# A change to a kernel

A Trainium2 kernel in raw Bass. Each change is traced through the code before it is run; then its result is given, and at the end why.

## The inputs

From the reference program:

~~~python
kernel_name = 'mk_gnn_preln_d1_gnn_r64_6fc7b8'
_drawn_inputs = setup_inputs
def setup_inputs(seed: int=0):
    np.random.seed(seed)
    _w = jnp.asarray
    def _rec_inputs():
        import jax
        import jax.numpy as jnp
        _gk = jax.random.key(seed)
        x = -0.0003713 + 1 * jax.random.normal(jax.random.fold_in(_gk, 1), (100000, 256), jnp.float32)
        src = jax.random.randint(jax.random.fold_in(_gk, 2), (25000,), 0, 100000, jnp.int32)
        dst = jax.random.randint(jax.random.fold_in(_gk, 3), (25000,), 0, 100000, jnp.int32)
        _o = jnp.argsort(dst, stable=True)
        src = src[_o]
        dst = dst[_o]
        return (x, src, dst)
    x, src, dst = _rec_inputs()
    def _L0_gnn_setup():
        import jax, jax.numpy as jnp
        import numpy as np
        N = 50000
        E = 12500
        F = 256
        H = 4
        D = 64
        HD = H * D
        key = jax.random.key(seed)
        ks = jax.random.split(key, 16)
        s = 0.05
        inp = {'feat': jax.random.normal(ks[0], (N, F), jnp.float32), 'src': jax.random.randint(ks[1], (E,), 0, N, dtype=jnp.int32), 'dst': jax.random.randint(ks[2], (E,), 0, N, dtype=jnp.int32), 'Wq': jax.random.normal(ks[3], (F, HD), jnp.float32) * s, 'bq': jnp.zeros((HD,), jnp.float32), 'Wk': jax.random.normal(ks[4], (F, HD), jnp.float32) * s, 'bk': jnp.zeros((HD,), jnp.float32), 'Wv': jax.random.normal(ks[5], (F, HD), jnp.float32) * s, 'bv': jnp.zeros((HD,), jnp.float32), 'Wskip': jax.random.normal(ks[6], (F, HD), jnp.float32) * s, 'bskip': jnp.zeros((HD,), jnp.float32), 'Wg': jax.random.normal(ks[7], (3 * HD, 1), jnp.float32) * s, 'bg': jnp.zeros((1,), jnp.float32), 'ln_scale': jnp.ones((HD,), jnp.float32), 'ln_bias': jnp.zeros((HD,), jnp.float32), 'prelu_alpha': jnp.asarray(0.25, jnp.float32)}
        return inp
    _L0_gnn_all = _L0_gnn_setup()
    _L0_gnn_in = {k: v for k, v in _L0_gnn_all.items() if k in ('Wq', 'bq', 'Wk', 'bk', 'Wv', 'bv', 'Wskip', 'bskip', 'Wg', 'bg', 'ln_scale', 'ln_bias', 'prelu_alpha')}
    del _L0_gnn_all
    return {'x': x, 'src': src, 'dst': dst, 'L0_gnn_Wq': _L0_gnn_in['Wq'], 'L0_gnn_bq': _L0_gnn_in['bq'], 'L0_gnn_Wk': _L0_gnn_in['Wk'], 'L0_gnn_bk': _L0_gnn_in['bk'], 'L0_gnn_Wv': _L0_gnn_in['Wv'], 'L0_gnn_bv': _L0_gnn_in['bv'], 'L0_gnn_Wskip': _L0_gnn_in['Wskip'], 'L0_gnn_bskip': _L0_gnn_in['bskip'], 'L0_gnn_Wg': _L0_gnn_in['Wg'], 'L0_gnn_bg': _L0_gnn_in['bg'], 'L0_gnn_ln_scale': _L0_gnn_in['ln_scale'], 'L0_gnn_ln_bias': _L0_gnn_in['ln_bias'], 'L0_gnn_prelu_alpha': _L0_gnn_in['prelu_alpha']}
def setup_inputs(seed=0):
    import zlib
    import numpy as np
    out = dict(_drawn_inputs(seed))
    spreads = {'L0_gnn_bq': (0.0, 0.8),
     'L0_gnn_bk': (0.0, 0.8),
     'L0_gnn_bv': (0.0, 0.273),
     'L0_gnn_bskip': (0.0, 0.1),
     'L0_gnn_ln_scale': (1.0, 0.2),
     'L0_gnn_ln_bias': (0.0, 0.1)}
    factors = {'L0_gnn_Wq': 8.0, 'L0_gnn_Wk': 8.0}
    for name, (base, spread) in spreads.items():
        noise = np.random.default_rng([zlib.crc32(name.encode()), seed]).standard_normal(out[name].shape)
        drawn = base * np.exp(spread * noise) if base else spread * noise
        out[name] = jnp.asarray(drawn.astype(out[name].dtype))
    for name, factor in factors.items():
        out[name] = (out[name] * factor).astype(out[name].dtype)
    return out
~~~

## The kernel

This version passes the check below. Parts that the changes do not touch are left out, as marked.

~~~python
import concourse.bass as bass
from concourse import mybir
from contextlib import ExitStack
def gnn_layer(nc, x, src, dst, w_q, b_q, w_k, b_k, w_v, b_v, w_skip, b_skip, w_gate, b_gate,
              ln_scale, ln_bias, prelu_alpha, out):
    fp32 = mybir.dt.float32
    bf16 = mybir.dt.bfloat16
    i32 = mybir.dt.int32
    ALU = mybir.AluOpType
    ACT = mybir.ActivationFunctionType
    AX = mybir.AxisListType
    P = 128
    N, F = x.shape
    C = F // P
    EPS = 1e-5
    R = 4
    ROWS = P * R
    BLOCKS = -(-N // ROWS)
    XS = 8
    US = 4
    AHEAD = 5
    FIRST_SLOT = BLOCKS % XS
    MAIN = (BLOCKS - 1 - AHEAD) // XS
    E = src.shape[0]
    H = 4
    D = F // H
    V = D + 2
    T = -(-E // P)
    G = -(-T // R)
    TP = G * R
    HALF = TP // 2
    SCORE_SCALE = float(D) ** -0.5
    BIG = 1e30
    SKIP_ROW = float(1 << 20)
    META = 2 * R + R * H
    EU = 8
    EMAIN = (G - 2) // EU
    WB = dict(q=0, k=F, v=2 * F, s=2 * F + H * (D + 1), d=2 * F + H * (D + 1) + F + 1)
    BW = WB['d'] + F + 1
    def block_rows(tensor, k, j=None):
        if isinstance(k, int) and k == BLOCKS - 1:
            return tensor[N - ROWS:N, :].rearrange("(p r) f -> p (r f)", r=R)
        blocks = tensor[0:(BLOCKS - 1) * ROWS, :].rearrange("(n p r) f -> n p (r f)", p=P, r=R)
        if isinstance(k, int):
            return blocks[k, :, :]
        return blocks[bass.ds(k, 1), :, :].rearrange("n p m -> p (n m)")
    ctx = ExitStack()
    with ctx:
        def sb(name, shape, dt=fp32):
            return ctx.enter_context(nc.sbuf_tensor(name, shape, dt))
        def ps(name, shape, dt=fp32):
            return ctx.enter_context(nc.psum_tensor(name, shape, dt))
        def sem(name):
            return ctx.enter_context(nc.semaphore(name))
        wskip_sb = sb("wskip_sb", [P, C, F + 1])
        wq_sb = sb("wq_sb", [P, C, F])
        wk_sb = sb("wk_sb", [P, C, F])
        wv_sb = sb("wv_sb", [P, C, H, D + 1])
        bq_bc = sb("bq_bc", [P, F])
        bk_bc = sb("bk_bc", [P, F])
        bv_bc = sb("bv_bc", [P, F])
        g23_bc = sb("g23_bc", [P, F])
        negalpha_bc = sb("negalpha_bc", [P, 1])
        last_row = sb("last_row", [P, P])
        wd_sb = sb("wd_sb", [P, C, F + 1])
        gate_rows = sb("gate_rows", [P, 3, F])
        g13_bc = sb("g13_bc", [P, F])
# ... lines 68 to 70 left out
        alpha_bc = sb("alpha_bc", [P, 1])
        bgate_bc = sb("bgate_bc", [P, 1])
        ident = sb("ident", [P, P])
        ones3 = sb("ones3", [3, P], bf16)
# ... lines 75 to 77 left out
        bias3 = sb("bias3", [3, BW], bf16)
        nhalf = sb("nhalf", [P, 2 * R])
        ones4 = sb("ones4", [P, R])
        eps4 = sb("eps4", [P, 2 * R])
        xt = sb("xt", [P, XS, R * F])
        xn = sb("xn", [P, 2, R * F])
        hT = sb("hT", [P, 2, R * C * P])
        wy = sb("wy", [P, 2, R, F + 1])
        ut = sb("ut", [P, US, R * F])
        pos = sb("pos", [P, 2, R * F])
        neg = sb("neg", [P, 2, R * F])
# ... lines 89 to 119 left out
        vals = sb("vals", [P, R, H * V])
# ... lines 121 to 133 left out
        mmv = sb("mmv", [P, R, 2])
        mrstd = sb("mrstd", [P, R])
        xstats = sb("xstats", [P, 2, R, 6])
        xmv = sb("xmv", [P, 2, R, 2])
        var_scale = sb("var_scale", [P, R])
        xrstd = sb("xrstd", [P, 2, R])
        pool_mark = sb("pool_mark", [P, 2, EU])
        wait_mark = sb("wait_mark", [P, 1])
        sq_scr = sb("sq_scr", [P, R, F])
        ssq = sb("ssq", [P, 2, R])
        egate = sb("egate", [P, 2, R])
        root_eps = sb("root_eps", [P, 1])
        xbias = sb("xbias", [P, 2, R])
        gate2 = sb("gate2", [P, 2, R])
        yscale = sb("yscale", [P, 2, R])
        hT_ps = ps("hT_ps", [P, 2, 512])
        y_ps = ps("y_ps", [P, R, 512])
        agg_ps = ps("agg_ps", [P, 512])
        carry_ps = ps("carry_ps", [P, 512])
        ehT_ps = hT_ps[:, 0, :]
        qk_ps = y_ps[:, 0, :]
        v_ps = y_ps[:, 1, 0:H * (D + 1)]
        sk_ps = y_ps[:, 2, 0:F + 1]
# ... lines 157 to 162 left out
        ident_ready = sem("ident_ready")
        setup_step = sem("setup_step")
        setup_done = sem("setup_done")
        x_loaded = [sem(f"x_loaded{s}") for s in range(XS)]
        u_stored = [sem(f"u_stored{s}") for s in range(US)]
        xstats_ready = sem("xstats_ready")
        xmv_ready = sem("xmv_ready")
        xvar_ready = sem("xvar_ready")
        xrow_ready = sem("xrow_ready")
        xrstd_ready = sem("xrstd_ready")
        xbias_ready = sem("xbias_ready")
        e_xbias_ready = sem("e_xbias_ready")
        xn_ready = sem("xn_ready")
        hTps_ready = sem("hTps_ready")
        hT_ready = sem("hT_ready")
        y_ready = sem("y_ready")
        ysq_ready = sem("ysq_ready")
        egate_ready = sem("egate_ready")
        yscaled = sem("yscaled")
        gate_var_ready = sem("gate_var_ready")
        yscale_ready = sem("yscale_ready")
        u_ready = sem("u_ready")
        pos_ready = sem("pos_ready")
        neg_ready = sem("neg_ready")
        row_ready = sem("row_ready")
        NLOAD = 9 + 4 * C
# ... lines 189 to 195 left out
        e_qk_ps_ready = sem("e_qk_ps_ready")
        e_vsk_ps_ready = sem("e_vsk_ps_ready")
# ... lines 198 to 242 left out
        def steady(engine, step, first, last):
            for k in range(first, XS):
                step(k, k)
            with engine.Fori(1, MAIN) as i:
                loop_turn[0] = i
                for j in range(XS):
                    step(i * XS + j, j)
            for k in range(MAIN * XS, last):
                step(k, k % XS)
        def live(k, shift):
            return not isinstance(k, int) or 0 <= k + shift < BLOCKS
        def turns(k, j, n, shift):
            if isinstance(k, int):
                return (k + shift) // n
            return loop_turn[0] * (XS // n) + (j + shift) // n
        @block.sync
        def _(sp):
            for k in range(2):
                sp.dma_start(xt[:, k, :], block_rows(x, k)).then_inc(x_loaded[k], 16)
            sp.dma_start(gate_rows[:, :, :], w_gate.rearrange("(o a f) c -> o (a f c)", o=1, a=3).to_broadcast([P, 3 * F])).then_inc(loaded, 16)
            for c in range(C):
                for w_sb, w in ((wskip_sb[:, c, 0:F], w_skip), (wq_sb[:, c, :], w_q), (wk_sb[:, c, :], w_k)):
                    sp.dma_start(w_sb, w[c * P:(c + 1) * P, :]).then_inc(loaded, 16)
                sp.dma_start(wv_sb[:, c, :, 0:D], w_v[c * P:(c + 1) * P, :].rearrange("p (h d) -> p h d", h=H)).then_inc(loaded, 16)
            for row, vec, n in ((bskip_bc, b_skip, F), (bq_bc, b_q, F), (bk_bc, b_k, F), (bv_bc, b_v, F), (lns_bc, ln_scale, F), (lnb_bc, ln_bias, F),
                                (alpha_bc, prelu_alpha, 1), (bgate_bc, b_gate, 1)):
                sp.dma_start(row[:, 0:n], vec.rearrange("(o f) -> o f", o=1).to_broadcast([P, n])).then_inc(loaded, 16)
            def step(k, j):
                if live(k, AHEAD):
                    if not isinstance(k, int) or k + AHEAD >= XS:
                        sp.wait_ge(pos_ready, k + AHEAD - XS + 1)
                    s = (j + AHEAD) % XS
                    sp.dma_start(xt[:, s, :], block_rows(x, k + AHEAD)).then_inc(x_loaded[s], 16)
                if live(k, -3):
                    sp.wait_ge(row_ready, k - 2)
                    if isinstance(k, int) and k - 3 == BLOCKS - 1:
                        for s in range(US):
                            sp.wait_ge(u_stored[s], 16 * ((BLOCKS - 1) // US + (s < (BLOCKS - 1) % US)))
                    s = (j - 3) % US
                    sp.dma_start(block_rows(out, k - 3), ut[:, s, :]).then_inc(u_stored[s], 16)
            sp.wait_ge(table_step, 1)
            full = E // (2 * P)
            for n, (vec, shift) in enumerate(((src, 0), (dst, 0), (dst, 1))):
                left = E - full * 2 * P - shift
                sp.dma_start(nat_i[0:full, n, :], vec[shift:shift + full * 2 * P].rearrange("(p m) -> p m", p=full)).then_inc(edges_loaded, 16)
                sp.dma_start(nat_i[full:full + 1, n, 0:left],
                             vec[full * 2 * P + shift:E].rearrange("(p m) -> p m", p=1)).then_inc(edges_loaded, 16)
            for k in range(2, AHEAD):
                sp.dma_start(xt[:, k, :], block_rows(x, k)).then_inc(x_loaded[k], 16)
            steady(sp, step, 0, BLOCKS + 3)
            for s in range(US):
                sp.wait_ge(u_stored[s], 16 * (BLOCKS // US + (s < BLOCKS % US)))
            sp.sem_inc(dense_written, 1)
        def e_steady(engine, step, first, last):
            for g in range(first, EU):
                step(g, g)
            with engine.Fori(1, EMAIN) as i:
                loop_turn[0] = i
                for j in range(EU):
                    step(i * EU + j, j)
            for g in range(EMAIN * EU, last):
                step(g, g % EU)
        def e_live(g, shift):
            return not isinstance(g, int) or 0 <= g + shift < G
        def e_past(g, shift):
            return not isinstance(g, int) or g + shift >= 0
# ... lines 309 to 313 left out
        def _(pool):
            nc.gpsimd.memset(ones3[:, :], 1.0).then_inc(ident_ready, 1)
            nc.gpsimd.memset(nhalf[:, :], -0.5).then_inc(ident_ready, 1)
            nc.gpsimd.memset(var_scale[:, 0:R - 1], 1.0).then_inc(ident_ready, 1)
            nc.gpsimd.memset(var_scale[:, R - 1:R], 1.0 / F).then_inc(ident_ready, 1)
            nc.gpsimd.memset(root_eps[:, :], EPS ** 0.5).then_inc(ident_ready, 1)
            nc.gpsimd.memset(ones4[:, :], 1.0).then_inc(ident_ready, 1)
            nc.gpsimd.memset(eps4[:, :], EPS).then_inc(ident_ready, 1)
            nc.gpsimd.memset(ident[:, :], 0.0).then_inc(ident_ready, 1)
            nc.gpsimd.memset(last_row[:, :], 0.0).then_inc(ident_ready, 1)
            nc.gpsimd.memset(nat_i[:, 0, :], 0).then_inc(ident_ready, 1)
            nc.gpsimd.memset(nat_i[:, 1, :], N).then_inc(ident_ready, 1)
            nc.gpsimd.memset(nat_i[:, 2, :], N + 1).then_inc(ident_ready, 1)
            pool.wait_ge(ident_ready, 12)
            nc.gpsimd.affine_select(out=ident[:, :], in_=ident[:, :], compare_op=ALU.not_equal, fill=1.0, base=0,
                                    pattern=[[-1, P]], channel_multiplier=1).then_inc(ident_ready, 1)
            nc.gpsimd.affine_select(out=last_row[:, :], in_=last_row[:, :], compare_op=ALU.not_equal, fill=1.0, base=-(P - 1),
                                    pattern=[[0, P]], channel_multiplier=1).then_inc(ident_ready, 1)
            pool.wait_ge(ident_ready, 14)
            nc.gpsimd.memset(key_cols[:, 0:1], -1.0).then_inc(table_step, 1)
            last_node = pool.to_reg(N - 1)
            def x_rstd(k, b):
                if not isinstance(k, int) or k >= 2:
                    pool.wait_ge(xn_ready, k - 1)
                pool.wait_ge(xmv_ready, k + 1)
                pool.wait_ge(xrow_ready, 2 * k + 2)
                nc.gpsimd.tensor_tensor(xrstd[:, b, :], xmv[:, b, :, 1], var_scale[:, :], ALU.mult).then_inc(xvar_ready, 1)
                pool.wait_ge(xvar_ready, 2 * k + 1)
                nc.gpsimd.tensor_tensor(xrstd[:, b, :], xrstd[:, b, :], eps4[:, 0:R], ALU.add).then_inc(xvar_ready, 1)
                pool.wait_ge(xvar_ready, 2 * k + 2)
                nc.gpsimd.tensor_tensor(xrstd[:, b, :], xrstd[:, b, :], nhalf[:, 0:R], ALU.pow).then_inc(xrstd_ready, 1)
            def y_scale(k, b):
                pool.wait_ge(egate_ready, 2 * k + 2)
                nc.gpsimd.tensor_tensor(yscale[:, b, :], gate2[:, b, :], ssq[:, b, :], ALU.add).then_inc(gate_var_ready, 1)
                pool.wait_ge(gate_var_ready, k + 1)
                nc.gpsimd.tensor_tensor(yscale[:, b, :], yscale[:, b, :], nhalf[:, 0:R], ALU.pow).then_inc(yscale_ready, 1)
            def step(k, j):
                if live(k, -1):
                    y_scale(k - 1, (j - 1) % 2)
                if live(k, 3):
                    x_rstd(k + 3, (j + 1) % 2)
                if isinstance(k, int) and k == BLOCKS - 4:
                    gather_first(0, 0)
                if isinstance(k, int) and k == BLOCKS - 3:
                    gather_tiles(0, 0, R // 2, R)
                if isinstance(k, int) and k == BLOCKS - 2:
                    gather_first(1, 1)
                if isinstance(k, int) and k == BLOCKS - 1:
                    gather_tiles(1, 1, R // 2, R)
            def gather_first(g, j):
# ... lines 364 to 371 left out
                if e_past(g, -2):
                    pool.wait_ge(e_xn_ready, R * (g - 1))
                if e_past(g, -XS):
                    pool.wait_ge(e_pos_ready, g - XS + 1)
                else:
                    pool.wait_ge(pos_ready, BLOCKS - XS + g + 1)
                nc.gpsimd.tensor_tensor(pool_mark[:, 0, j % EU:j % EU + 1], ones4[:, 0:1], ones4[:, 0:1], ALU.add)
                gather_tiles(g, j, 0, R // 2)
            def gather_tiles(g, j, first, last):
                for r in range(first, last):
                    nc.gpsimd.indirect_dma_start(
                        out=xsrc[:, j % 2, r * F:(r + 1) * F], out_offset=None, in_=x[:, :],
                        in_offset=bass.IndirectOffsetOnAxis(ap=idx_b[:, j % EU, r:r + 1], axis=0),
                        bounds_check=last_node, oob_is_err=True).then_inc(src_loaded[j % 2], 16)
                    nc.gpsimd.indirect_dma_start(
                        out=xt[:, (j + FIRST_SLOT) % XS, r * F:(r + 1) * F], out_offset=None, in_=x[:, :],
                        in_offset=bass.IndirectOffsetOnAxis(ap=idx_b[:, j % EU, R + r:R + r + 1], axis=0),
                        bounds_check=last_node, oob_is_err=True).then_inc(dst_loaded[j % XS], 16)
            def edge_rstd(g, b):
                pool.wait_ge(e_mv_ready, g + 1)
                nc.gpsimd.tensor_tensor(erstd[:, b, :], emv[:, b, :, 1], eps4[:, :], ALU.add).then_inc(e_var_ready, 1)
                pool.wait_ge(e_var_ready, g + 1)
                nc.gpsimd.tensor_tensor(erstd[:, b, :], erstd[:, b, :], nhalf[:, :], ALU.pow).then_inc(e_rstd_ready, 1)
            x_rstd(0, 0)
            x_rstd(1, 1)
            x_rstd(2, 0)
            steady(pool, step, 0, BLOCKS + 2)
            def e_step(g, j):
                if e_live(g, 2):
# ... lines 401 to 426 left out
        def _(dve):
            setup_count = [0]
            def chain(ins):
                setup_count[0] += 1
                ins.then_inc(setup_step, 1)
                dve.wait_ge(setup_step, setup_count[0])
            def x_stats(k, j):
                b = j % 2
                dve.wait_ge(x_loaded[j % XS], 16 * (turns(k, j, XS, 0) + 1))
                for r in range(R - 1):
                    last = nc.vector.bn_stats(xstats[:, b, r, :], xt[:, j % XS, r * F:(r + 1) * F])
                last.then_inc(xstats_ready, 1)
                dve.wait_ge(xstats_ready, k + 1)
                nc.vector.memset(wait_mark[:, :], 0.0)
                for r in range(R - 1):
                    last = nc.vector.bn_aggr(xmv[:, b, r, :], xstats[:, b, r, :])
                last.then_inc(xmv_ready, 1)
            def x_bias(k, j):
                b = j % 2
                dve.wait_ge(xrstd_ready, k + 1)
                if not isinstance(k, int) or k >= 2:
                    dve.wait_ge(xn_ready, k - 1)
                nc.vector.scalar_tensor_tensor(out=xbias[:, b, :], in0=xmv[:, b, :, 0], scalar=-1.0, in1=xrstd[:, b, :],
                                               op0=ALU.mult, op1=ALU.mult).then_inc(xbias_ready, 1)
            def edge_stats(g, j):
                b = j % 2
# ... lines 453 to 469 left out
            def step(k, j):
                if live(k, 3):
                    x_stats(k + 3, j + 3)
                if live(k, 0):
                    for half in range(2):
                        dve.wait_ge(ysq_ready, 4 * k + 2 * half + 2)
                        sl = slice(2 * half, 2 * half + 2)
                        nc.vector.tensor_tensor(wy[:, j % 2, sl, :], y_ps[:, sl, 0:F + 1],
                                                lns_bc[:, None, :].to_broadcast([P, 2, F + 1]), ALU.mult).then_inc(yscaled, 1)
                if live(k, -3):
                    s = (j - 3) % US
                    dve.wait_ge(neg_ready, k - 2)
                    dve.wait_ge(pos_ready, k - 2)
                    nc.vector.scalar_tensor_tensor(out=ut[:, s, :], in0=neg[:, (j - 3) % 2, :], scalar=negalpha_bc[:, 0:1],
                                                   in1=pos[:, (j - 3) % 2, :], op0=ALU.mult, op1=ALU.add).then_inc(row_ready, 1)
                if live(k, 3):
                    x_bias(k + 3, j + 3)
                if live(k, -1):
                    s = (j - 1) % US
                    dve.wait_ge(yscale_ready, k)
                    dve.wait_ge(yscaled, 2 * k)
                    if not isinstance(k, int) or k - 1 >= US:
                        dve.wait_ge(u_stored[s], 16 * turns(k, j, US, -1))
                    for r in range(R):
                        last = nc.vector.scalar_tensor_tensor(out=ut[:, s, r * F:(r + 1) * F], in0=wy[:, (j - 1) % 2, r, 0:F],
                                                              scalar=yscale[:, (j - 1) % 2, r:r + 1], in1=lnb_bc[:, :],
                                                              op0=ALU.mult, op1=ALU.add)
                    last.then_inc(u_ready, 1)
                    dve.wait_ge(u_ready, k)
                    nc.vector.scalar_tensor_tensor(out=pos[:, (j - 1) % 2, :], in0=ut[:, s, :], scalar=0.0,
                                                   in1=xt[:, (j - 1) % XS, :], op0=ALU.max, op1=ALU.add).then_inc(pos_ready, 1)
                if isinstance(k, int) and k == BLOCKS:
                    edge_stats(0, 0)
                if isinstance(k, int) and k == BLOCKS + 1:
                    edge_bias(0, 0)
            def split_bias(lo, hi):
# ... lines 506 to 515 left out
                nc.vector.scalar_tensor_tensor(out=bias3[:, lo:hi], in0=part[:, 2, :], scalar=ident[0:3, 2:3],
                                               in1=sel, op0=ALU.mult, op1=ALU.add).then_inc(setup_done, 1)
            x_stats(0, 0)
            x_stats(1, 1)
            dve.wait_ge(loaded, 16 * NLOAD)
            dve.wait_ge(ident_ready, 14)
            chain(nc.vector.memset(lns_bc[:, F:F + 1], 1.0))
            chain(nc.vector.tensor_tensor(g13_bc[:, :], gate_rows[:, 0, :], gate_rows[:, 2, :], ALU.add))
            chain(nc.vector.tensor_tensor(g23_bc[:, :], gate_rows[:, 1, :], gate_rows[:, 2, :], ALU.subtract))
# ... lines 525 to 539 left out
            x_bias(1, 1)
            x_stats(2, 2)
            chain(nc.vector.tensor_scalar(negalpha_bc[:, :], alpha_bc[:, :], -1.0, None, ALU.mult))
            chain(nc.vector.memset(v_ring[:, :, :, 0], 1.0))
            chain(nc.vector.memset(seg_mask[:, :], 0.0))
            chain(nc.vector.memset(seg_maxT[:, :], 0.0))
            chain(nc.vector.memset(state[:, 1, R - 1, :], 0.0))
            chain(nc.vector.memset(maxes[:, 1, R - 1, :], 0.0))
            dve.wait_ge(edges_loaded, 16 * 6)
            SRC, DST, DSTROW, OUTROW, EQNEXT = range(5)
# ... lines 550 to 572 left out
            def column(n, h):
                return (agg_ps, carry_ps)[h][:, n * HALF:(n + 1) * HALF]
# ... lines 575 to 769 left out
            e_steady(dve, e_step, 0, G + 4)
        @block.scalar
        def _(act):
            act.wait_ge(ident_ready, 14)
            def x_norm(k, j):
                b = j % 2
                act.wait_ge(xbias_ready, k + 1)
                if not isinstance(k, int) or k >= 2:
                    act.wait_ge(hTps_ready, 2 * (k - 1))
                for r in range(R):
                    last = nc.scalar.activation(xn[:, b, r * F:(r + 1) * F], xt[:, j % XS, r * F:(r + 1) * F], ACT.Identity,
                                                bias=xbias[:, b, r:r + 1], scale=xrstd[:, b, r:r + 1])
                last.then_inc(xn_ready, 1)
            def row_stats(k, j):
                b, row = j % 2, xt[:, j % XS, (R - 1) * F:R * F]
                act.wait_ge(x_loaded[j % XS], 16 * (turns(k, j, XS, 0) + 1))
                nc.scalar.activation(vals[:, 2 * b, 0:F], row, ACT.Identity, scale=1.0 / F,
                                     accum_out=xmv[:, b, R - 1, 0:1]).then_inc(xrow_ready, 1)
                act.wait_ge(xrow_ready, 2 * k + 1)
                nc.scalar.activation(vals[:, 2 * b + 1, 0:F], row, ACT.Square, scale=-1.0, bias=xmv[:, b, R - 1, 0:1],
                                     accum_out=xmv[:, b, R - 1, 1:2]).then_inc(xrow_ready, 1)
            def relu_transposed(k, b):
                if not isinstance(k, int) or k >= 2:
                    act.wait_ge(y_ready, 2 * (k - 1))
                for half in range(2):
                    act.wait_ge(hTps_ready, 2 * k + half + 1)
                    nc.scalar.activation(hT[:, b, half * 512:(half + 1) * 512], hT_ps[:, half, :], ACT.Relu).then_inc(hT_ready, 1)
            def step(k, j):
                if live(k, 3):
                    row_stats(k + 3, j + 3)
                if live(k, -1):
                    b = (j - 1) % 2
                    act.wait_ge(yscaled, 2 * k)
                    nc.scalar.activation(egate[:, b, :], wy[:, b, :, F], ACT.Exp, scale=-1.0).then_inc(egate_ready, 1)
                    act.wait_ge(egate_ready, 2 * k - 1)
                    nc.scalar.activation(gate2[:, b, :], egate[:, b, :], ACT.Square, scale=EPS ** 0.5,
                                         bias=root_eps[:, 0:1]).then_inc(egate_ready, 1)
                if live(k, 1):
                    relu_transposed(k + 1, (j + 1) % 2)
                if live(k, 2):
                    x_norm(k + 2, j + 2)
                if live(k, 0):
                    for r in range(R):
                        if r == 0 and (not isinstance(k, int) or k >= 2):
                            act.wait_ge(gate_var_ready, k - 1)
                        if r % 2 == 0:
                            act.wait_ge(y_ready, 2 * k + r // 2 + 1)
                        nc.scalar.activation(sq_scr[:, r, :], y_ps[:, r, 0:F], ACT.Square, scale=F ** -0.5,
                                             accum_out=ssq[:, j % 2, r:r + 1]).then_inc(ysq_ready, 1)
                if live(k, -2):
                    act.wait_ge(u_ready, k - 1)
                    if not isinstance(k, int) or k >= 4:
                        act.wait_ge(row_ready, k - 3)
                    nc.scalar.activation(neg[:, j % 2, :], ut[:, (j - 2) % US, :], ACT.Relu, scale=-1.0).then_inc(neg_ready, 1)
            row_stats(0, 0)
            row_stats(1, 1)
            x_norm(0, 0)
            row_stats(2, 2)
            x_norm(1, 1)
            relu_transposed(0, 0)
            steady(act, step, 0, BLOCKS + 2)
# ... lines 831 to 904 left out
            e_steady(act, e_step, 0, G + 4)
        @block.tensor
        def _(pe):
            pe.wait_ge(ident_ready, 14)
            def transposes(k, b):
                pe.wait_ge(xn_ready, k + 1)
                for half in range(2):
                    if not isinstance(k, int) or k >= 1:
                        pe.wait_ge(hT_ready, 2 * (k - 1) + half + 1)
                    for q in range(4):
                        c = 4 * half + q
                        last = nc.tensor.transpose(hT_ps[:, half, q * P:(q + 1) * P], xn[:, b, c * P:(c + 1) * P], ident[:, :])
                    last.then_inc(hTps_ready, 1)
            def project(k, b):
                for r in range(R):
                    if r % 2 == 0:
                        pe.wait_ge(hT_ready, 2 * k + r // 2 + 1)
                        if not isinstance(k, int) or k >= 1:
                            pe.wait_ge(yscaled, 2 * (k - 1) + r // 2 + 1)
                    nc.tensor.matmul(y_ps[:, r, 0:F + 1], ones3[:, :], bias3[:, WB["d"]:WB["d"] + F + 1], start=True, stop=False)
                    for c in range(C):
                        last = nc.tensor.matmul(y_ps[:, r, 0:F + 1], hT[:, b, (C * r + c) * P:(C * r + c + 1) * P],
                                                wd_sb[:, c, :], start=False, stop=(c == C - 1))
                    if r % 2 == 1:
                        last.then_inc(y_ready, 1)
            def step(k, j):
                if live(k, 1):
                    transposes(k + 1, (j + 1) % 2)
                if live(k, 0):
                    project(k, j % 2)
# ... lines 935 to 955 left out
                        last = nc.tensor.transpose(ehT_ps[:, (side * C + c) * P:(side * C + c + 1) * P],
                                                   xn[:, side, (C * r + c) * P:(C * r + c + 1) * P], ident[:, :])
                last.then_inc(e_hTps_ready, 1)
            def project_edges(out_ps, side, r, weights, at, n):
                nc.tensor.matmul(out_ps, ones3[:, :], bias3[:, at:at + n], start=True, stop=False)
                for c in range(C):
                    last = nc.tensor.matmul(out_ps, hT[:, r % 2, (side * C + c) * P:(side * C + c + 1) * P], weights[c],
                                            start=False, stop=(c == C - 1))
                return last
            def score_rows(g, j):
                pe.wait_ge(e_score_ready, g + 1)
                pe.wait_ge(e_meta_ready, g + 1)
                if e_past(g, -1):
# ... lines 969 to 993 left out
            def e_step(g, j):
                for r in range(R):
                    t = g * R + r
                    if e_live(g, 0):
                        pe.wait_ge(e_hT_ready, t + 1)
                        if e_past(g, -1) or r >= 1:
                            pe.wait_ge(e_qk_copied, t)
                        project_edges(qk_ps[:, 0:F], 0, r, [wq_sb[:, c, :] for c in range(C)], WB['q'], F)
                        project_edges(qk_ps[:, F:2 * F], 1, r, [wk_sb[:, c, :] for c in range(C)], WB['k'], F).then_inc(e_qk_ps_ready, 1)
                        if r < R - 1:
                            edge_transposes(g, r + 1)
                        elif e_live(g, 1):
# ... lines 1006 to 1015 left out
                    if e_live(g, 0):
                        if e_past(g, -1) or r >= 1:
                            pe.wait_ge(e_vsk_copied, 2 * t)
                        project_edges(v_ps, 0, r, [wv_sb[:, c, :, :].rearrange("p h v -> p (h v)") for c in range(C)], WB['v'], H * (D + 1))
                        project_edges(sk_ps, 1, r, [wskip_sb[:, c, :] for c in range(C)], WB['s'], F + 1).then_inc(e_vsk_ps_ready, 1)
                    if r != 3 and r != 0 and e_live(g, -2):
                        aggregate(g - 2, j - 2, r - 1)
                    if r == 3 and e_live(g, -2):
# ... lines 1024 to 1028 left out
_NAMES = ['x', 'src', 'dst', 'L0_gnn_Wq', 'L0_gnn_bq', 'L0_gnn_Wk', 'L0_gnn_bk', 'L0_gnn_Wv', 'L0_gnn_bv',
          'L0_gnn_Wskip', 'L0_gnn_bskip', 'L0_gnn_Wg', 'L0_gnn_bg', 'L0_gnn_ln_scale', 'L0_gnn_ln_bias',
          'L0_gnn_prelu_alpha']
def kernel(**inputs):
# ... lines 1033 to 1037 left out
    for name in _NAMES:
# ... lines 1039 to 1042 left out
        args.append(nc.dram_tensor(f"in_{name}", a.shape, mybir.dt.from_np(a.dtype), kind="ExternalInput").ap())
    shape = inputs['x'].shape
    args.append(nc.dram_tensor("out_rows", shape, mybir.dt.float32, kind="ExternalOutput").ap())
# ... lines 1046 to 1049 left out
~~~

## The check

Each version is built for the chip and then run in the instruction-level simulator with its race detector on. The run must end, and the outputs must be finite and agree with the reference within bounds. A version can fail by a data race, a semaphore race, a deadlock, NaN or inf, wrong values, a read of memory that it has not written, or a refusal by the build. The simulator fills memory that was never written with NaN and refuses most reads of bytes that still belong to an earlier tile.

## Change 1, to the kernel above

~~~diff
--- before.py
+++ after.py
@@ -61,6 +61,7 @@
         bv_bc = sb("bv_bc", [P, F])
         g23_bc = sb("g23_bc", [P, F])
         negalpha_bc = sb("negalpha_bc", [P, 1])
+        onemalpha_bc = sb("onemalpha_bc", [P, 1])
         last_row = sb("last_row", [P, P])
         wd_sb = sb("wd_sb", [P, C, F + 1])
         gate_rows = sb("gate_rows", [P, 3, F])
@@ -134,18 +135,19 @@
         mmv = sb("mmv", [P, R, 2])
         mrstd = sb("mrstd", [P, R])
         xstats = sb("xstats", [P, 2, R, 6])
-        xmv = sb("xmv", [P, 2, R, 2])
-        var_scale = sb("var_scale", [P, R])
-        xrstd = sb("xrstd", [P, 2, R])
+        moments = sb("moments", [P, 2, 2 * R, 2])
+        guard = sb("guard", [P, 2, 2 * R])
+        rsqrt2 = sb("rsqrt2", [P, 2, 2 * R])
+        xmv = moments[:, :, 0:R, :]
+        xrstd = rsqrt2[:, :, 0:R]
+        yscale = rsqrt2[:, :, R:2 * R]
+        gate2 = guard[:, :, R:2 * R]
         pool_mark = sb("pool_mark", [P, 2, EU])
         wait_mark = sb("wait_mark", [P, 1])
         sq_scr = sb("sq_scr", [P, R, F])
-        ssq = sb("ssq", [P, 2, R])
         egate = sb("egate", [P, 2, R])
         root_eps = sb("root_eps", [P, 1])
         xbias = sb("xbias", [P, 2, R])
-        gate2 = sb("gate2", [P, 2, R])
-        yscale = sb("yscale", [P, 2, R])
         hT_ps = ps("hT_ps", [P, 2, 512])
         y_ps = ps("y_ps", [P, R, 512])
         agg_ps = ps("agg_ps", [P, 512])
@@ -167,9 +169,8 @@
         u_stored = [sem(f"u_stored{s}") for s in range(US)]
         xstats_ready = sem("xstats_ready")
         xmv_ready = sem("xmv_ready")
-        xvar_ready = sem("xvar_ready")
-        xrow_ready = sem("xrow_ready")
-        xrstd_ready = sem("xrstd_ready")
+        guarded = sem("guarded")
+        rsqrt_ready = sem("rsqrt_ready")
         xbias_ready = sem("xbias_ready")
         e_xbias_ready = sem("e_xbias_ready")
         xn_ready = sem("xn_ready")
@@ -179,10 +180,8 @@
         ysq_ready = sem("ysq_ready")
         egate_ready = sem("egate_ready")
         yscaled = sem("yscaled")
-        gate_var_ready = sem("gate_var_ready")
-        yscale_ready = sem("yscale_ready")
         u_ready = sem("u_ready")
-        pos_ready = sem("pos_ready")
+        ux_ready = sem("ux_ready")
         neg_ready = sem("neg_ready")
         row_ready = sem("row_ready")
         NLOAD = 9 + 4 * C
@@ -270,7 +269,7 @@
             def step(k, j):
                 if live(k, AHEAD):
                     if not isinstance(k, int) or k + AHEAD >= XS:
-                        sp.wait_ge(pos_ready, k + AHEAD - XS + 1)
+                        sp.wait_ge(ux_ready, k + AHEAD - XS + 1)
                     s = (j + AHEAD) % XS
                     sp.dma_start(xt[:, s, :], block_rows(x, k + AHEAD)).then_inc(x_loaded[s], 16)
                 if live(k, -3):
@@ -314,8 +313,7 @@
         def _(pool):
             nc.gpsimd.memset(ones3[:, :], 1.0).then_inc(ident_ready, 1)
             nc.gpsimd.memset(nhalf[:, :], -0.5).then_inc(ident_ready, 1)
-            nc.gpsimd.memset(var_scale[:, 0:R - 1], 1.0).then_inc(ident_ready, 1)
-            nc.gpsimd.memset(var_scale[:, R - 1:R], 1.0 / F).then_inc(ident_ready, 1)
+            nc.gpsimd.memset(guard[:, :, 0:R], EPS).then_inc(ident_ready, 1)
             nc.gpsimd.memset(root_eps[:, :], EPS ** 0.5).then_inc(ident_ready, 1)
             nc.gpsimd.memset(ones4[:, :], 1.0).then_inc(ident_ready, 1)
             nc.gpsimd.memset(eps4[:, :], EPS).then_inc(ident_ready, 1)
@@ -324,34 +322,33 @@
             nc.gpsimd.memset(nat_i[:, 0, :], 0).then_inc(ident_ready, 1)
             nc.gpsimd.memset(nat_i[:, 1, :], N).then_inc(ident_ready, 1)
             nc.gpsimd.memset(nat_i[:, 2, :], N + 1).then_inc(ident_ready, 1)
-            pool.wait_ge(ident_ready, 12)
+            pool.wait_ge(ident_ready, 11)
             nc.gpsimd.affine_select(out=ident[:, :], in_=ident[:, :], compare_op=ALU.not_equal, fill=1.0, base=0,
                                     pattern=[[-1, P]], channel_multiplier=1).then_inc(ident_ready, 1)
             nc.gpsimd.affine_select(out=last_row[:, :], in_=last_row[:, :], compare_op=ALU.not_equal, fill=1.0, base=-(P - 1),
                                     pattern=[[0, P]], channel_multiplier=1).then_inc(ident_ready, 1)
-            pool.wait_ge(ident_ready, 14)
+            pool.wait_ge(ident_ready, 13)
             nc.gpsimd.memset(key_cols[:, 0:1], -1.0).then_inc(table_step, 1)
             last_node = pool.to_reg(N - 1)
-            def x_rstd(k, b):
-                if not isinstance(k, int) or k >= 2:
-                    pool.wait_ge(xn_ready, k - 1)
-                pool.wait_ge(xmv_ready, k + 1)
-                pool.wait_ge(xrow_ready, 2 * k + 2)
-                nc.gpsimd.tensor_tensor(xrstd[:, b, :], xmv[:, b, :, 1], var_scale[:, :], ALU.mult).then_inc(xvar_ready, 1)
-                pool.wait_ge(xvar_ready, 2 * k + 1)
-                nc.gpsimd.tensor_tensor(xrstd[:, b, :], xrstd[:, b, :], eps4[:, 0:R], ALU.add).then_inc(xvar_ready, 1)
-                pool.wait_ge(xvar_ready, 2 * k + 2)
-                nc.gpsimd.tensor_tensor(xrstd[:, b, :], xrstd[:, b, :], nhalf[:, 0:R], ALU.pow).then_inc(xrstd_ready, 1)
-            def y_scale(k, b):
-                pool.wait_ge(egate_ready, 2 * k + 2)
-                nc.gpsimd.tensor_tensor(yscale[:, b, :], gate2[:, b, :], ssq[:, b, :], ALU.add).then_inc(gate_var_ready, 1)
-                pool.wait_ge(gate_var_ready, k + 1)
-                nc.gpsimd.tensor_tensor(yscale[:, b, :], yscale[:, b, :], nhalf[:, 0:R], ALU.pow).then_inc(yscale_ready, 1)
+            def rsqrts(n, b, lo, hi):
+                nc.gpsimd.tensor_tensor(rsqrt2[:, b, lo:hi], moments[:, b, lo:hi, 1], guard[:, b, lo:hi], ALU.add).then_inc(guarded, 1)
+                pool.wait_ge(guarded, n + 1)
+                nc.gpsimd.tensor_tensor(rsqrt2[:, b, lo:hi], rsqrt2[:, b, lo:hi], nhalf[:, lo:hi], ALU.pow).then_inc(rsqrt_ready, 1)
             def step(k, j):
-                if live(k, -1):
-                    y_scale(k - 1, (j - 1) % 2)
-                if live(k, 3):
-                    x_rstd(k + 3, (j + 1) % 2)
+                if live(k, 3) or live(k, -1):
+                    if live(k, 3):
+                        pool.wait_ge(xmv_ready, k + 4)
+                        pool.wait_ge(xn_ready, k + 2)
+                    if live(k, -1):
+                        pool.wait_ge(egate_ready, 2 * k)
+                        if not isinstance(k, int) or k >= 3:
+                            pool.wait_ge(u_ready, k - 2)
+                    rsqrts(k + 3, (j + 1) % 2, 0 if live(k, 3) else R, 2 * R if live(k, -1) else R)
+                if live(k, -2):
+                    pool.wait_ge(u_ready, k - 1)
+                    if not isinstance(k, int) or k >= 4:
+                        pool.wait_ge(row_ready, k - 3)
+                    nc.gpsimd.tensor_tensor(pos[:, j % 2, :], ut[:, (j - 2) % US, :], xt[:, (j - 2) % XS, :], ALU.add).then_inc(ux_ready, 1)
                 if isinstance(k, int) and k == BLOCKS - 4:
                     gather_first(0, 0)
                 if isinstance(k, int) and k == BLOCKS - 3:
@@ -374,7 +371,7 @@
                 if e_past(g, -XS):
                     pool.wait_ge(e_pos_ready, g - XS + 1)
                 else:
-                    pool.wait_ge(pos_ready, BLOCKS - XS + g + 1)
+                    pool.wait_ge(ux_ready, BLOCKS - XS + g + 1)
                 nc.gpsimd.tensor_tensor(pool_mark[:, 0, j % EU:j % EU + 1], ones4[:, 0:1], ones4[:, 0:1], ALU.add)
                 gather_tiles(g, j, 0, R // 2)
             def gather_tiles(g, j, first, last):
@@ -392,9 +389,11 @@
                 nc.gpsimd.tensor_tensor(erstd[:, b, :], emv[:, b, :, 1], eps4[:, :], ALU.add).then_inc(e_var_ready, 1)
                 pool.wait_ge(e_var_ready, g + 1)
                 nc.gpsimd.tensor_tensor(erstd[:, b, :], erstd[:, b, :], nhalf[:, :], ALU.pow).then_inc(e_rstd_ready, 1)
-            x_rstd(0, 0)
-            x_rstd(1, 1)
-            x_rstd(2, 0)
+            for k in range(3):
+                pool.wait_ge(xmv_ready, k + 1)
+                if k == 2:
+                    pool.wait_ge(xn_ready, 1)
+                rsqrts(k, k % 2, 0, R)
             steady(pool, step, 0, BLOCKS + 2)
             def e_step(g, j):
                 if e_live(g, 2):
@@ -433,17 +432,17 @@
             def x_stats(k, j):
                 b = j % 2
                 dve.wait_ge(x_loaded[j % XS], 16 * (turns(k, j, XS, 0) + 1))
-                for r in range(R - 1):
+                for r in range(R):
                     last = nc.vector.bn_stats(xstats[:, b, r, :], xt[:, j % XS, r * F:(r + 1) * F])
                 last.then_inc(xstats_ready, 1)
                 dve.wait_ge(xstats_ready, k + 1)
                 nc.vector.memset(wait_mark[:, :], 0.0)
-                for r in range(R - 1):
+                for r in range(R):
                     last = nc.vector.bn_aggr(xmv[:, b, r, :], xstats[:, b, r, :])
                 last.then_inc(xmv_ready, 1)
             def x_bias(k, j):
                 b = j % 2
-                dve.wait_ge(xrstd_ready, k + 1)
+                dve.wait_ge(rsqrt_ready, k + 1)
                 if not isinstance(k, int) or k >= 2:
                     dve.wait_ge(xn_ready, k - 1)
                 nc.vector.scalar_tensor_tensor(out=xbias[:, b, :], in0=xmv[:, b, :, 0], scalar=-1.0, in1=xrstd[:, b, :],
@@ -471,6 +470,8 @@
                 if live(k, 3):
                     x_stats(k + 3, j + 3)
                 if live(k, 0):
+                    if not isinstance(k, int) or k >= 2:
+                        dve.wait_ge(u_ready, k - 1)
                     for half in range(2):
                         dve.wait_ge(ysq_ready, 4 * k + 2 * half + 2)
                         sl = slice(2 * half, 2 * half + 2)
@@ -479,14 +480,14 @@
                 if live(k, -3):
                     s = (j - 3) % US
                     dve.wait_ge(neg_ready, k - 2)
-                    dve.wait_ge(pos_ready, k - 2)
-                    nc.vector.scalar_tensor_tensor(out=ut[:, s, :], in0=neg[:, (j - 3) % 2, :], scalar=negalpha_bc[:, 0:1],
+                    dve.wait_ge(ux_ready, k - 2)
+                    nc.vector.scalar_tensor_tensor(out=ut[:, s, :], in0=neg[:, (j - 3) % 2, :], scalar=onemalpha_bc[:, 0:1],
                                                    in1=pos[:, (j - 3) % 2, :], op0=ALU.mult, op1=ALU.add).then_inc(row_ready, 1)
                 if live(k, 3):
                     x_bias(k + 3, j + 3)
                 if live(k, -1):
                     s = (j - 1) % US
-                    dve.wait_ge(yscale_ready, k)
+                    dve.wait_ge(rsqrt_ready, k + 4)
                     dve.wait_ge(yscaled, 2 * k)
                     if not isinstance(k, int) or k - 1 >= US:
                         dve.wait_ge(u_stored[s], 16 * turns(k, j, US, -1))
@@ -495,9 +496,6 @@
                                                               scalar=yscale[:, (j - 1) % 2, r:r + 1], in1=lnb_bc[:, :],
                                                               op0=ALU.mult, op1=ALU.add)
                     last.then_inc(u_ready, 1)
-                    dve.wait_ge(u_ready, k)
-                    nc.vector.scalar_tensor_tensor(out=pos[:, (j - 1) % 2, :], in0=ut[:, s, :], scalar=0.0,
-                                                   in1=xt[:, (j - 1) % XS, :], op0=ALU.max, op1=ALU.add).then_inc(pos_ready, 1)
                 if isinstance(k, int) and k == BLOCKS:
                     edge_stats(0, 0)
                 if isinstance(k, int) and k == BLOCKS + 1:
@@ -518,7 +516,7 @@
             x_stats(0, 0)
             x_stats(1, 1)
             dve.wait_ge(loaded, 16 * NLOAD)
-            dve.wait_ge(ident_ready, 14)
+            dve.wait_ge(ident_ready, 13)
             chain(nc.vector.memset(lns_bc[:, F:F + 1], 1.0))
             chain(nc.vector.tensor_tensor(g13_bc[:, :], gate_rows[:, 0, :], gate_rows[:, 2, :], ALU.add))
             chain(nc.vector.tensor_tensor(g23_bc[:, :], gate_rows[:, 1, :], gate_rows[:, 2, :], ALU.subtract))
@@ -540,6 +538,7 @@
             x_bias(1, 1)
             x_stats(2, 2)
             chain(nc.vector.tensor_scalar(negalpha_bc[:, :], alpha_bc[:, :], -1.0, None, ALU.mult))
+            chain(nc.vector.tensor_scalar(onemalpha_bc[:, :], alpha_bc[:, :], -1.0, 1.0, ALU.mult, ALU.add))
             chain(nc.vector.memset(v_ring[:, :, :, 0], 1.0))
             chain(nc.vector.memset(seg_mask[:, :], 0.0))
             chain(nc.vector.memset(seg_maxT[:, :], 0.0))
@@ -770,7 +769,7 @@
             e_steady(dve, e_step, 0, G + 4)
         @block.scalar
         def _(act):
-            act.wait_ge(ident_ready, 14)
+            act.wait_ge(ident_ready, 13)
             def x_norm(k, j):
                 b = j % 2
                 act.wait_ge(xbias_ready, k + 1)
@@ -780,14 +779,6 @@
                     last = nc.scalar.activation(xn[:, b, r * F:(r + 1) * F], xt[:, j % XS, r * F:(r + 1) * F], ACT.Identity,
                                                 bias=xbias[:, b, r:r + 1], scale=xrstd[:, b, r:r + 1])
                 last.then_inc(xn_ready, 1)
-            def row_stats(k, j):
-                b, row = j % 2, xt[:, j % XS, (R - 1) * F:R * F]
-                act.wait_ge(x_loaded[j % XS], 16 * (turns(k, j, XS, 0) + 1))
-                nc.scalar.activation(vals[:, 2 * b, 0:F], row, ACT.Identity, scale=1.0 / F,
-                                     accum_out=xmv[:, b, R - 1, 0:1]).then_inc(xrow_ready, 1)
-                act.wait_ge(xrow_ready, 2 * k + 1)
-                nc.scalar.activation(vals[:, 2 * b + 1, 0:F], row, ACT.Square, scale=-1.0, bias=xmv[:, b, R - 1, 0:1],
-                                     accum_out=xmv[:, b, R - 1, 1:2]).then_inc(xrow_ready, 1)
             def relu_transposed(k, b):
                 if not isinstance(k, int) or k >= 2:
                     act.wait_ge(y_ready, 2 * (k - 1))
@@ -795,8 +786,8 @@
                     act.wait_ge(hTps_ready, 2 * k + half + 1)
                     nc.scalar.activation(hT[:, b, half * 512:(half + 1) * 512], hT_ps[:, half, :], ACT.Relu).then_inc(hT_ready, 1)
             def step(k, j):
-                if live(k, 3):
-                    row_stats(k + 3, j + 3)
+                if live(k, 1):
+                    relu_transposed(k + 1, (j + 1) % 2)
                 if live(k, -1):
                     b = (j - 1) % 2
                     act.wait_ge(yscaled, 2 * k)
@@ -804,27 +795,22 @@
                     act.wait_ge(egate_ready, 2 * k - 1)
                     nc.scalar.activation(gate2[:, b, :], egate[:, b, :], ACT.Square, scale=EPS ** 0.5,
                                          bias=root_eps[:, 0:1]).then_inc(egate_ready, 1)
-                if live(k, 1):
-                    relu_transposed(k + 1, (j + 1) % 2)
                 if live(k, 2):
                     x_norm(k + 2, j + 2)
                 if live(k, 0):
                     for r in range(R):
                         if r == 0 and (not isinstance(k, int) or k >= 2):
-                            act.wait_ge(gate_var_ready, k - 1)
+                            act.wait_ge(guarded, k + 3)
                         if r % 2 == 0:
                             act.wait_ge(y_ready, 2 * k + r // 2 + 1)
                         nc.scalar.activation(sq_scr[:, r, :], y_ps[:, r, 0:F], ACT.Square, scale=F ** -0.5,
-                                             accum_out=ssq[:, j % 2, r:r + 1]).then_inc(ysq_ready, 1)
+                                             accum_out=moments[:, j % 2, R + r, 1:2]).then_inc(ysq_ready, 1)
                 if live(k, -2):
                     act.wait_ge(u_ready, k - 1)
                     if not isinstance(k, int) or k >= 4:
                         act.wait_ge(row_ready, k - 3)
                     nc.scalar.activation(neg[:, j % 2, :], ut[:, (j - 2) % US, :], ACT.Relu, scale=-1.0).then_inc(neg_ready, 1)
-            row_stats(0, 0)
-            row_stats(1, 1)
             x_norm(0, 0)
-            row_stats(2, 2)
             x_norm(1, 1)
             relu_transposed(0, 0)
             steady(act, step, 0, BLOCKS + 2)
@@ -905,7 +891,7 @@
             e_steady(act, e_step, 0, G + 4)
         @block.tensor
         def _(pe):
-            pe.wait_ge(ident_ready, 14)
+            pe.wait_ge(ident_ready, 13)
             def transposes(k, b):
                 pe.wait_ge(xn_ready, k + 1)
                 for half in range(2):
@@ -916,17 +902,17 @@
                         last = nc.tensor.transpose(hT_ps[:, half, q * P:(q + 1) * P], xn[:, b, c * P:(c + 1) * P], ident[:, :])
                     last.then_inc(hTps_ready, 1)
             def project(k, b):
-                for r in range(R):
-                    if r % 2 == 0:
-                        pe.wait_ge(hT_ready, 2 * k + r // 2 + 1)
-                        if not isinstance(k, int) or k >= 1:
-                            pe.wait_ge(yscaled, 2 * (k - 1) + r // 2 + 1)
-                    nc.tensor.matmul(y_ps[:, r, 0:F + 1], ones3[:, :], bias3[:, WB["d"]:WB["d"] + F + 1], start=True, stop=False)
-                    for c in range(C):
-                        last = nc.tensor.matmul(y_ps[:, r, 0:F + 1], hT[:, b, (C * r + c) * P:(C * r + c + 1) * P],
-                                                wd_sb[:, c, :], start=False, stop=(c == C - 1))
-                    if r % 2 == 1:
-                        last.then_inc(y_ready, 1)
+                for half in range(2):
+                    if not isinstance(k, int) or k >= 1:
+                        pe.wait_ge(yscaled, 2 * (k - 1) + half + 1)
+                    for r in (2 * half, 2 * half + 1):
+                        nc.tensor.matmul(y_ps[:, r, 0:F + 1], ones3[:, :], bias3[:, WB["d"]:WB["d"] + F + 1], start=True, stop=False)
+                    pe.wait_ge(hT_ready, 2 * k + half + 1)
+                    for r in (2 * half, 2 * half + 1):
+                        for c in range(C):
+                            last = nc.tensor.matmul(y_ps[:, r, 0:F + 1], hT[:, b, (C * r + c) * P:(C * r + c + 1) * P],
+                                                    wd_sb[:, c, :], start=False, stop=(c == C - 1))
+                    last.then_inc(y_ready, 1)
             def step(k, j):
                 if live(k, 1):
                     transposes(k + 1, (j + 1) % 2)
@@ -956,11 +942,12 @@
                         last = nc.tensor.transpose(ehT_ps[:, (side * C + c) * P:(side * C + c + 1) * P],
                                                    xn[:, side, (C * r + c) * P:(C * r + c + 1) * P], ident[:, :])
                 last.then_inc(e_hTps_ready, 1)
-            def project_edges(out_ps, side, r, weights, at, n):
+            def bias_rows(out_ps, at, n):
                 nc.tensor.matmul(out_ps, ones3[:, :], bias3[:, at:at + n], start=True, stop=False)
+            def project_edges(out_ps, side, r, weights, ends):
                 for c in range(C):
                     last = nc.tensor.matmul(out_ps, hT[:, r % 2, (side * C + c) * P:(side * C + c + 1) * P], weights[c],
-                                            start=False, stop=(c == C - 1))
+                                            start=False, stop=(ends and c == C - 1))
                 return last
             def score_rows(g, j):
                 pe.wait_ge(e_score_ready, g + 1)
@@ -998,8 +985,9 @@
                         pe.wait_ge(e_hT_ready, t + 1)
                         if e_past(g, -1) or r >= 1:
                             pe.wait_ge(e_qk_copied, t)
-                        project_edges(qk_ps[:, 0:F], 0, r, [wq_sb[:, c, :] for c in range(C)], WB['q'], F)
-                        project_edges(qk_ps[:, F:2 * F], 1, r, [wk_sb[:, c, :] for c in range(C)], WB['k'], F).then_inc(e_qk_ps_ready, 1)
+                        bias_rows(qk_ps[:, :], WB['q'], 2 * F)
+                        project_edges(qk_ps[:, 0:F], 0, r, [wq_sb[:, c, :] for c in range(C)], False)
+                        project_edges(qk_ps[:, F:2 * F], 1, r, [wk_sb[:, c, :] for c in range(C)], True).then_inc(e_qk_ps_ready, 1)
                         if r < R - 1:
                             edge_transposes(g, r + 1)
                         elif e_live(g, 1):
@@ -1016,8 +1004,10 @@
                     if e_live(g, 0):
                         if e_past(g, -1) or r >= 1:
                             pe.wait_ge(e_vsk_copied, 2 * t)
-                        project_edges(v_ps, 0, r, [wv_sb[:, c, :, :].rearrange("p h v -> p (h v)") for c in range(C)], WB['v'], H * (D + 1))
-                        project_edges(sk_ps, 1, r, [wskip_sb[:, c, :] for c in range(C)], WB['s'], F + 1).then_inc(e_vsk_ps_ready, 1)
+                        bias_rows(v_ps, WB['v'], H * (D + 1))
+                        bias_rows(sk_ps, WB['s'], F + 1)
+                        project_edges(v_ps, 0, r, [wv_sb[:, c, :, :].rearrange("p h v -> p (h v)") for c in range(C)], True)
+                        project_edges(sk_ps, 1, r, [wskip_sb[:, c, :] for c in range(C)], True).then_inc(e_vsk_ps_ready, 1)
                     if r != 3 and r != 0 and e_live(g, -2):
                         aggregate(g - 2, j - 2, r - 1)
                     if r == 3 and e_live(g, -2):
~~~

### Trace

1. The hunks, in order:
   - Adds `onemalpha_bc`.
   - Packs `xmv`/`ssq` into `moments`, `gate2` plus epsilon into `guard`, and `xrstd`/`yscale` into `rsqrt2`.
   - Replaces `xvar_ready`, `xrow_ready`, `xrstd_ready`, `gate_var_ready`, `yscale_ready` and `pos_ready` with `guarded`, `rsqrt_ready` and `ux_ready`.
   - SP and the gather wait on `ux_ready`.
   - Pool has one memset fewer, so `ident_ready` goes 14→13; merged `rsqrts`; the `pos` add moves to Pool.
   - DVE does all R rows of statistics, gains a `u_ready` wait, uses `onemalpha_bc`, and loses the pos op.
   - ACT loses `row_stats`, runs relu earlier, and waits on `guarded`.
   - PE issues bias matmuls first in `project`; edge bias rows for q and k are merged in one bank.

2. `ident_ready`. The memsets are ones3, nhalf, guard, root_eps, ones4, eps4, ident, last_row and three nat_i: 11. Two affine selects give 13. Every printed wait uses 11 or 13, and `eps4` still serves `edge_rstd`.

3. Sizes. `BLOCKS` = 196, `MAIN` = 190//8 = 23, so the loop covers k = 8..183 and the tail starts at 184. Pool runs k = 0..197. SBUF growth is 13 floats per partition, which is small; no total can be formed.

4. Does the count of `rsqrts` match its waits? The prologue gives n = 0, 1, 2. Steps have `live(k, 3)` for k ≤ 192 or `live(k, -1)` for 1 ≤ k ≤ 196, so each of k = 0..196 makes one call with n = k+3. k=0 covers 0:R, k=1..192 covers 0:2R, and 193..196 covers R:2R. The add makes `guarded` n+1 and the pow makes `rsqrt_ready` n+1. `x_bias(k + 3)` waits for k+4, and the scaling of block k-1 also waits for k+4. At k=196 that is 200, supplied by n=199.

5. Buffer halves: b = (j+1)%2 is the parity of both block k+3 and block k-1, and ACT writes ssq of block k at `j % 2`. At k=1, b=0 takes block 4 and block 0. The parities agree.

6. Are the add's inputs complete? `xmv_ready` k+4 covers the new statistics. `egate_ready` 2k covers gate2 of block k-1. That Exp followed `yscaled` 2k, which followed `ysq_ready` 4k, so all four ssq values are present. `guard[:, :, 0:R]` was memset before Pool's wait of 11. At k=0 the unwritten upper half is outside lo:hi. The mean slots of the upper rows are never read. No NaN source appears here.

7. Overwrites of `rsqrt2`. xrstd of block k+1 is read by `x_norm` and `x_bias`; `xn_ready` k+2 covers both. The prologue's n=2 waits for `xn_ready` 1. yscale of block k-3 is read by DVE before `u_ready` k-2, and Pool waits for that from k=3. At k=1 and k=2 the halves have no earlier yscale reader.

8. Overwrites of `moments`. `x_stats(m)` follows `x_bias(m-2)`, which waited `rsqrt_ready` m-1, so the add n=m-2 is done. ACT's ssq of block k must follow the add for block k-2, made at Pool step k-1 with n=k+2; its wait is `guarded` k+3. At k=2 this is 5, from Pool step 1, n=4. gate2 of block k-1 replaces block k-3, read by the add n=k+1. `yscaled` 2k comes from DVE step k-1, after DVE step k-2 waited `rsqrt_ready` k+2. Ordered.

9. Does removing the pos op leave `wy` open? `wy` of block k replaces block k-2. DVE readers are closed by the new `dve.wait_ge(u_ready, k - 1)`. ACT's Exp of block k-2 is covered by DVE step k-1's wait `rsqrt_ready` k+3, behind Pool's `egate_ready` 2(k-1).

10. The new Pool add reads `ut` and `xt` of block k-2 after `u_ready` k-1, and that chain includes `x_loaded`. It writes `pos[:, j % 2]`, last read for block k-4, closed by `row_ready` k-3 from k=4. DVE overwrites `ut` in place for block k-3 only after `neg_ready` and `ux_ready` k-2. The next scaled block in that slot waits `u_stored`. SP reloads the slot of block k-3 after `ux_ready` k-2, when all its readers are behind. All operands are SBUF, as GpSimd requires.

11. Algebra: u = max(u,0) - relu(-u), so u + x + (1-alpha)*relu(-u) = max(u,0) - alpha*relu(-u) + x. `onemalpha_bc` is alpha*(-1)+1, chained before the steps. Values agree. For row R-1, bn statistics replace mean and squared-deviation sums, consistent with the other rows and with epsilon added.

12. Can the engines form a cycle? At step k:
   - PE transposes k+1 need ACT step k-1.
   - ACT relu needs those; its Exp needs DVE step k-1; its squares need PE project k and Pool step k-1.
   - DVE starts with `x_stats(k + 3)`, then needs ACT's squares, then Pool step k.
   - Pool step k needs DVE's leading `x_stats`, ACT's Exp (placed before the squares), and DVE step k-1 for u and row.

   No arc returns. SP's load for block k+5 needs Pool step k-1 only, while DVE uses it at step k+2.

13. Start and tail. Pool n=0 and 1 need only `xmv_ready`; DVE then makes biases, ACT normalises block 0, and n=2 goes on. At Pool step 192 `gather_first(0, 0)` waits `ux_ready` 189; Pool has already issued block 190's add, so it cannot block on itself. Slot 4 held block 188. At g=7 the wait is 196, met at step 197. DVE step 198 needs `ux_ready` 196, whose add needs only DVE step 196. That holds even though `edge_bias(0, 0)` sits in DVE step 197. The DVE dense `steady` call is left out.

14. PE `project`: the bias matmul now precedes the `hT_ready` wait. Bank reuse is still held by `yscaled` 2(k-1)+half+1, which follows ACT's squares. The four r values use four banks, so interleaved starts do not clear one another. For k=0, could bias3 be read early? The wait on `setup_done` before PE's first projection is in left-out lines; nothing printed shows it missing.

15. Edge bias: `bias_rows(qk_ps[:, :], WB['q'], 2 * F)` writes 512 fp32, one 2 KiB bank. The k bias sits at F right after q, so columns match. One start sets every written bit, and q and k then accumulate on disjoint columns. The Trainium skill's PSUM page says a second `first_mm` in the bank would clear bits; only one remains, ahead of both. It also says `last_mm` has no effect, so q's missing stop does not change its sum. v and sk use banks 1 and 2 after the same `e_vsk_copied` wait.

16. Weighing. Riskiest is Pool's in-place shared `rsqrt2` write, closed by `xn_ready` k+2 and `u_ready` k-2, with `pos` closed by `row_ready` k-3. The residual doubt is the unseen `setup_done` wait ahead of the earlier bias matmul. No fault follows from the printed lines, so a pass is forecast.

Verdict before the run: it passes the check (chance of passing: 87 in 100).

### Result

The version passed the check. It also gave the right result on a Trainium2 chip.

## Why change 1 passed

A near version failed with a data race:

~~~text
RaceCondition: Single-core race (core 0)
WRITE(wy) without proper synchronization with prior op READ(wy) which is DVE instruction #3387, but this WRITE is only synchronized with DVE instructions through #3386.
Prior Instruction I-2494 : DVE TensorScalarPtr wait:S[u_stored3]>=752 out=[dt.float32@ut_set+3072:[[4096, 128], [1, 256]]] in=[dt.float32@wy_set+1028:[[2056, 128], [1, 256]], dt.float32@rsqrt2_set+12:[[16, 128], [1, 1]], dt.float32@lnb_bc_set:[[256, 128], [1, 256]]] op0=AluOpType.mult reverse0=False op1=AluOpType.add reverse1=False apply_transpose=False is_tensor_scalar_addr=False is_scalar_tensor_tensor=True is_tensor_tensor_scan=False negate_second_output=False 
[cut]
~~~

From that version to this one:

~~~diff
--- before.py
+++ after.py
@@ -471,4 +471,6 @@
                     x_stats(k + 3, j + 3)
                 if live(k, 0):
+                    if not isinstance(k, int) or k >= 2:
+                        dve.wait_ge(u_ready, k - 1)
                     for half in range(2):
                         dve.wait_ge(ysq_ready, 4 * k + 2 * half + 2)
~~~

The weak spot is `wy`, which has two halves. At DVE step k the `yscaled` multiply writes block k over block k-2, whose last DVE readers are step k-1's scaling ops. The old kernel had `dve.wait_ge(u_ready, k)` before the `pos` op, and the change removes it. The new `dve.wait_ge(u_ready, k - 1)` means block k-2 is fully scaled before the overwrite.

The near version lacked only that wait. Its prior READ has `wy_set+1028`, which is half 1, row 0; `ut_set+3072` is slot 3. `u_stored3>=752` is 16·47, so this is block 191, read at step 192. The writer, not printed in full, is likely block 193's multiply at step 193.

Step 193 is the first without `x_stats`. Until then its `dve.wait_ge(xstats_ready, k + 1)`, on an instruction issued after those reads, likely ordered them too. Instruction #3386 is likely `x_bias(195)`, reached through `xbias_ready`, `x_norm` and `ysq_ready`; #3387, the first scaling op, is not reached.

The rule is from the message: queue order alone does not order a DVE write after a DVE read. The Trainium skill calls the queue strict FIFO, and the same-engine data hazard that its VectorE page names is read-after-write. The near version on a chip: not run.

The trace in hindsight. Step 9 decided it: it names the `wy` reuse and the `u_ready` wait that closes it. It did not see that step 193 is where `x_stats` stops covering, and step 16 ranked `rsqrt2` as riskiest instead.

Step 12 is false in "needs Pool step k-1 only": SP is in order, so the load for block k+5 also follows step k-1's `sp.wait_ge(row_ready, ...)`, which asks for k-3 and is met by DVE step k-1. No cycle results.

Steps 13 (DVE `steady` call) and 14 (the `setup_done` wait) rested on left-out lines. The pass settles step 14's doubt for the simulator, and the correct chip run agrees without proving the order.

To carry over. When a change removes an op together with its same-engine wait, list the buffer overwrites that wait also ordered, and check them in the tail steps where other waits, such as those in `x_stats`, are no longer issued.
